# Merging of the per-sequence permutation matmuls into two-sequence matmuls with block layouts, a key-split of the last third-part sum, a reordered vector prologue, and retuned schedule estimates

A Trainium2 kernel in raw Bass, reviewed for correctness before it was run.

## The reference

~~~python
import numpy as np
import jax
import jax.numpy as jnp
def _softmax(x, axis=-1):
    return jax.nn.softmax(x, axis=axis)
def _gelu(x):
    return jax.nn.gelu(x, approximate=True)
def _silu(x):
    return jax.nn.silu(x)
def _sigmoid(x):
    return jax.nn.sigmoid(x)
def _layernorm(x, axis=-1, eps=1e-05):
    m = jnp.mean(x, axis=axis, keepdims=True)
    v = jnp.var(x, axis=axis, keepdims=True)
    return (x - m) / jnp.sqrt(v + eps)
def _scatter_add(tgt, idx, src, axis=0):
    return tgt.at[idx].add(src)
def _segment_sum(src, seg, n):
    return jax.ops.segment_sum(src, seg, n)
kernel_name = 'mk_gnn_preln_d1_gnn_r8_d11a39'
def setup_inputs(seed: int=0):
    np.random.seed(seed)
    _w = jnp.asarray
    def _rec_inputs():
        import jax
        import jax.numpy as jnp
        _gk = jax.random.key(seed)
        x = -0.0005121 + 1.001 * jax.random.normal(jax.random.fold_in(_gk, 1), (6250, 64), jnp.float32)
        src = jax.random.randint(jax.random.fold_in(_gk, 2), (200000,), 0, 6250, jnp.int32)
        dst = jax.random.randint(jax.random.fold_in(_gk, 3), (200000,), 0, 6250, jnp.int32)
        _o = jnp.argsort(dst, stable=True)
        src = src[_o]
        dst = dst[_o]
        edge_type_16 = jax.random.randint(jax.random.fold_in(_gk, 12), (200000,), 0, 16, jnp.int32)
        return (x, src, dst, edge_type_16)
    x, src, dst, edge_type_16 = _rec_inputs()
    def _L0_gnn_setup():
        import jax, jax.numpy as jnp
        import numpy as np
        N_NODES = 6250
        N_EDGES = 100000
        D_IN = 64
        D_OUT = 64
        NUM_RELS = 16
        key = jax.random.key(seed)
        k1, k2, k3, k4, k5 = jax.random.split(key, 5)
        feat = jax.random.normal(k1, (N_NODES, D_IN), dtype=jnp.float32)
        weight = jax.random.normal(k2, (NUM_RELS, D_IN, D_OUT), dtype=jnp.float32) * 0.05
        src = jax.random.randint(k3, (N_EDGES,), 0, N_NODES, dtype=jnp.int32)
        dst = jax.random.randint(k4, (N_EDGES,), 0, N_NODES, dtype=jnp.int32)
        etypes = jax.random.randint(k5, (N_EDGES,), 0, NUM_RELS, dtype=jnp.int32)
        return {'feat': feat, 'weight': weight, 'src': src, 'dst': dst, 'etypes': etypes}
    _L0_gnn_all = _L0_gnn_setup()
    _L0_gnn_in = {k: v for k, v in _L0_gnn_all.items() if k in ('weight',)}
    del _L0_gnn_all
    return {'x': x, 'src': src, 'dst': dst, 'edge_type_16': edge_type_16, 'L0_gnn_weight': _L0_gnn_in['weight']}
def reference(x, src, dst, edge_type_16, L0_gnn_weight):
    import jax
    import jax.numpy as jnp
    def _L0_gnn_ref(feat, weight, src, dst, etypes):
        import jax, jax.numpy as jnp
        import numpy as np
        N_NODES = 6250
        N_EDGES = 100000
        D_IN = 64
        D_OUT = 64
        NUM_RELS = 16
        num_rels = weight.shape[0]
        h_src = feat[src]
        msg = jnp.zeros((h_src.shape[0], weight.shape[2]), dtype=feat.dtype)
        for r in range(num_rels):
            mask = etypes == r
            msg = msg + h_src * mask[:, None].astype(feat.dtype) @ weight[r]
        out = jax.ops.segment_sum(msg, dst, num_segments=feat.shape[0])
        return out
    h = jnp.maximum(_layernorm(x, axis=-1), 0.0)
    x = x + _L0_gnn_ref(h, L0_gnn_weight, src, dst, edge_type_16)
    return x
_drawn_inputs = setup_inputs
def setup_inputs(seed=0):
    import zlib
    import numpy as np
    out = dict(_drawn_inputs(seed))
    spreads = {}
    factors = {}
    for name, (base, spread) in spreads.items():
        noise = np.random.default_rng([zlib.crc32(name.encode()), seed]).standard_normal(out[name].shape)
        drawn = base * np.exp(spread * noise) if base else spread * noise
        out[name] = jnp.asarray(drawn.astype(out[name].dtype))
    for name, factor in factors.items():
        out[name] = (out[name] * factor).astype(out[name].dtype)
    return out
~~~

## The kernel before

This version passed the check below.

Parts that the change does not touch are left out, as marked.

~~~python
import itertools
from contextlib import ExitStack
import numpy as np
import concourse.bass as bass
import concourse.mybir as mybir
F32 = mybir.dt.float32
F16 = mybir.dt.float16
BF16 = mybir.dt.bfloat16
I32 = mybir.dt.int32
ALU = mybir.AluOpType
ACT = mybir.ActivationFunctionType
AX = mybir.AxisListType.X
P = 128
EPS = 1e-5
BANK = 512
def spread(t, n):
    return t.rearrange("p (m o) -> p m o", o=1).to_broadcast([t.shape[0], t.shape[1], n])
def repeat(t, n):
    return t.rearrange("p (o m) -> p o m", o=1).to_broadcast([t.shape[0], n, t.shape[1]])
def gnn_program(nc, x, src, dst, etype, weight, out):
    N, D = x.shape
    E = src.shape[0]
    R = weight.shape[0]
    NT = -(-N // P)
    NLAST = N - (NT - 1) * P
    ROW = 3 * D
    RD = R * D
    assert 2 * D == P and RD == 2 * BANK
    NS, SJ, SQ, SK, SW, GR = 128, 7, 17, 3, 32, 4
    CAP = P // 2
    XC = P // GR
    assert XC == SW
    NPR, PT = NS // 2, 2 * SJ
    NGR = NS // GR
    KR, HCH, GB, MB = 22, ((0, 9), (9, SQ)), -(-SQ // 2), 9
    HPART, HRING = max(high - low for low, high in HCH), 3
    SEDGE = SJ * P
    KEYS = R * SW
    S_END = NS * SEDGE
    PJ, PW, PRING, PHOTS = 6, 32, 8, 6
    PEDGE = PJ * P
    NP = -(-(E - S_END) // PEDGE)
    PREST = E - S_END - (NP - 1) * PEDGE
    PFIRST = (PEDGE - PREST) // P
    PSKIP = PEDGE - PREST - PFIRST * P
    tiles_of = lambda m: range(PFIRST if m == NP - 1 else 0, PJ)
    rows_of = lambda m, j: slice(PSKIP if m == NP - 1 and j == PFIRST else 0, P)
    BCR = 2
    PAIRS = -(-NT // 2)
    TRING = 3
    NFULL = N // NT
    NODD = N - NFULL * NT
    EVEN, PEVEN = NFULL // 16 * 16, (NP - 1) // 16 * 16
    assert NS % GR == 0 and SQ * SK >= NT and NP <= P and NS <= P and NFULL == P - 1 and PSKIP in (0, 32, 64, 96)
    ROUND = 1.5 * 2.0 ** 23
    EARLY, SLOTS = 16, 50
    T_PIECES = 1 + 5 * (PAIRS - 1) + 2 * (NT - 2 * (PAIRS - 1))
    PIECES = T_PIECES + 4
    E_PIECES = 1 + 5 * EARLY
    T_PAIRS = -(-(PIECES - E_PIECES) // SLOTS)
    CHUNKS = [((0, 2), (2, 4), (4, 6), (6, 8), (8, GB)) if n < T_PAIRS else ((0, 3), (3, 6), (6, GB)) for n in range(NPR)]
    STREAM = [(n, c) for n in range(NPR) for c in range(len(CHUNKS[n]))]
    weigh_at = [1 if n >= T_PAIRS else 4 for n in range(NPR)]
    sum_at = (0, 0, 1, 2)
    def sort_pair(n, c, ahead, first, rest):
        if n == 0:
            return first.get(c)
# ... lines 68 to 89 left out
    ET = -(-E // P)
    EREM = E - (ET - 1) * P
    EB = -(-ET // P)
    GST = 8
    GS = ET // GST
    GTAIL = ET - GS * GST
    EBFULL = E // (P * P)
    RESTQ = E // P - EBFULL * P
    gbanks = tuple((b, min(b + 4, EB)) for b in range(0, EB, 4))
    PALL = sum(len(tiles_of(m)) for m in range(NP))
    before = lambda m: m * PJ
    marks, starts, now = [], [], 0.0
    for i, (n, c) in enumerate(STREAM):
        if c == 0:
            starts.append(now)
        now += 0.1
        for b in banks_of(n, c):
            now += 0.082 * SK * min(2, SQ - 2 * b)
            marks.append((now, "gat", n * GB + b + 1))
        now += 0.5 * len(pieces(n, c, range(10)))
        if i:
            now += 0.14
            last_n, last_c = STREAM[i - 1]
            for b in banks_of(last_n, last_c):
                now += 0.214 * (3 if 2 * b + 1 < SQ else 2)
                marks.append((now, "agg", last_n * SQ + min(2 * b + 2, SQ)))
        now += 0.72 * (c == 0 and n > T_PAIRS)
        for us, job, which in ((0.32, permuted, "z"), (0.43, turned, "relT"), (0.3, spilled, "xz"), (0.6, ranked, "ranked")):
            if job(n, c) is not None:
                now += us
                marks.append((now, which, job(n, c) + 1))
        if n >= 2 and n % 2 == 0 and c == weigh_at[n]:
            marks += [(now + 0.95, "mid", n // 2), (now + 1.9, "fl", n // 2)]
            now += 1.9
    starts.append(now)
    FIRST, LAST, LANDED, LEAST = starts[T_PAIRS] - 6.0, now - 24.0, 5.0, 0.6
    marks.sort()
    FETCHES = PALL + NGR
# ... lines 128 to 156 left out
    table = nc.dram_tensor("table", [NT * P * R, D], F32).ap()
    rel_dram = nc.dram_tensor("rel_dram", [NPR * SQ, P], F16).ap()
    ctx = ExitStack()
    sb = lambda name, shape, dt=F32: ctx.enter_context(nc.sbuf_tensor(name, shape, dt))
    sem = lambda name: ctx.enter_context(nc.semaphore(name))
    with ctx:
# ... lines 163 to 168 left out
        hT = sb("hT", [P, 2, P])
        row_idx = sb("row_idx", [P, PJ, NP], I32)
        key_p = sb("key_p", [P, PJ, NP])
        vals = sb("vals", [P, NS, SJ, 4], F16)
        ranges = sb("ranges", [P, PT, SQ], F16)
        ranks = sb("ranks", [P, PT, SQ])
        rank = sb("rank", [P, PT])
        spill_mask = sb("spill_mask", [P, PT], F16)
        spill_rank = sb("spill_rank", [P, NPR, PT])
        spill_hot = sb("spill_hot", [P, PT, XC], F16)
        spill_z = sb("spill_z", [P, 2, 4])
        spill_coef = sb("spill_coef", [P, 2, 4])
        spill_terms = sb("spill_terms", [P, 2, 4])
        spill_sum = sb("spill_sum", [P, 2])
        spill_row = sb("spill_row", [P, 2], I32)
        msg_x = sb("msg_x", [P, 2, D])
        win_x = sb("win_x", [P, 2, GR * SW])
        iota_own = sb("iota_own", [P, GR * SW])
        spreadv = sb("spreadv", [P, PT, 2, SQ], F16)
        z_sb = sb("z_sb", [P, 3, 2, SQ])
        rel_row = sb("rel_row", [SQ, 2, P], F16)
        iota_key = sb("iota_key", [P, R * SW], F16)
        iota_slot = sb("iota_slot", [P, P], F16)
        iota_range = sb("iota_range", [P, SQ], F16)
        iota_win = sb("iota_win", [P, PW])
        node_id = sb("node_id", [P, SK])
# ... lines 195 to 206 left out
        HOTC = HRING * SK * HPART * P // 2
        KHOTC = KR * R * SW // 2
# ... lines 209 to 221 left out
        for name in ("src_p", "typ_p", "dst_p"):
            nat[name] = sb(name, [P, PEDGE])[:, :]
        g_nat = {name: u1[:, i * EB * P:(i + 1) * EB * P] for i, name in enumerate(("src", "typ", "dst", "row", "dstf"))}
        U2 = BCR * SQ * P // 2 + MB * ROW + GR * KEYS + PT * CAP // 2
        u2 = sb("u2", [P, U2])
        a0 = 0
        bc = u2[:, a0:a0 + BCR * SQ * P // 2].bitcast(F16).rearrange("p (b c) -> p b c", b=BCR)
        a0 += BCR * SQ * P // 2
        msg_s = u2[:, a0:a0 + MB * ROW].bitcast(BF16).rearrange("p (b q c) -> p b q c", b=MB, q=2)
        a0 += MB * ROW
        agg = u2[:, a0:a0 + GR * KEYS].rearrange("p (s c) -> p s c", s=GR)
        a0 += GR * KEYS
        slot_hot = u2[:, a0:a0 + PT * CAP // 2].bitcast(F16).rearrange("p (c z) -> p c z", z=CAP)
        u3 = sb("u3", [P, TRING * 2 * RD])
        t_out = u3[:, :].rearrange("p (k t c) -> p k t c", k=TRING, t=2)
        msg_p = u3[:, 0:PRING * PJ * D].rearrange("p (b j d) -> p b j d", b=PRING, j=PJ)
        hot_p = u3[:, PRING * PJ * D:(PRING + PHOTS * PW // D) * PJ * D].rearrange("p (b j w) -> p b j w", b=PHOTS, j=PJ)
        g_row = u2[:, 0:EB * P].bitcast(I32)
        g_key = u2[:, EB * P:2 * EB * P]
        g_msg = u3[:, 0:GST * D].rearrange("p (t d) -> p t d", t=GST)
        g_hot = u3[:, GST * D:GST * D + GST * P].rearrange("p (t w) -> p t w", t=GST)
        g_idx = u3[:, GST * (D + P):GST * (D + P) + GST].bitcast(I32)
        ps = [ctx.enter_context(nc.psum_tensor(f"ps{i}", [P, BANK], F32)) for i in range(8)]
        CH = ((0, 16), (16, 32), (32, NT))
        chunk_of = lambda t: next(c for c, (a, b) in enumerate(CH) if a <= t < b)
        s_x = [sem(f"s_x{c}") for c in range(len(CH))]
        s_w, s_wc = sem("s_w"), sem("s_wc")
# ... lines 249 to 295 left out
        OB = 8
        out_groups = [(a, min(a + OB, NT)) for a in range(0, NT, OB)]
        def store_out(eng, which):
            n = 0
            for g, (a, b) in enumerate(out_groups):
# ... lines 301 to 304 left out
                for low, high in ((0, EVEN), (EVEN, NFULL)):
                    eng.dma_start(there[low:high, a:b, :], res[low:high, a:b, :]).then_inc(s_out[which], 16)
                    n += 16
                there = min(b, NODD)
                if there > a:
                    eng.dma_start(out[NFULL * NT + a:NFULL * NT + there, :].rearrange("(o t) d -> o t d", o=1),
                                  res[NFULL:P, a:there, :]).then_inc(s_out[which], 16)
                    n += 16
            eng.wait_ge(s_out[which], n)
        block = ctx.enter_context(nc.Block())
        @block.sync
        def _(sp):
            def load_x(c):
                a, b = CH[c]
                there = x[0:NFULL * NT, :].rearrange("(p t) d -> p t d", t=NT)
                for low, high in ((0, EVEN), (EVEN, NFULL)):
                    sp.dma_start(x_sb[low:high, a:b, :], there[low:high, a:b, :]).then_inc(s_x[c], 16)
                if a < NODD:
                    there = min(b, NODD)
                    sp.dma_start(x_sb[NFULL:P, a:there, :],
                                 x[NFULL * NT + a:NFULL * NT + there, :].rearrange("(o t) d -> o t d", o=1)).then_inc(s_x[c], 16)
                if b > NODD:
                    a = max(a, NODD)
# ... lines 328 to 337 left out
            def spread_rel(g):
                b = g % BCR
                sp.wait_ge(s_rel[g % 2], 16 * (g // 2 + 1))
                if g >= BCR:
                    sp.wait_ge(s_hot, len(HCH) * (g - BCR + 1))
                row = rel_dram[g * SQ:(g + 1) * SQ, :].rearrange("(o q) z -> o (q z)", o=1)
                sp.dma_start(bc[:, b, :], row.to_broadcast([P, SQ * P])).then_inc(s_bc[b], 16)
            for g in range(2):
                write_rel(g)
# ... lines 347 to 365 left out
        def _(pool):
# ... lines 367 to 404 left out
            def fetch_at_mark():
                (_, which, count), x = fetches.pop(0)
                pool.wait_ge(done[which], count)
                return x
            def fetch_spilled():
# ... lines 410 to 432 left out
            def general(pool):
                pool.wait_ge(s_over, 1)
                for name in ("src", "typ", "dst"):
                    pool.memset(g_nat[name][:, :], 0.0).then_inc(s_gpad, 1)
                pool.wait_ge(s_gE, len(gbanks))
                def gather(s, tiles):
                    pool.wait_ge(s_gix, s + 1)
# ... lines 440 to 451 left out
        def _(act):
# ... lines 453 to 455 left out
            for arr, name, s in ((src, "src_p", s_src_p), (etype, "typ_p", s_typ_p), (dst, "dst_p", s_dst_p)):
                there = arr[S_END:S_END + (NP - 1) * PEDGE].rearrange("(s f) -> s f", s=NP - 1)
                for low, high in ((0, PEVEN), (PEVEN, NP - 1)):
                    act.dma_start(nat[name][low:high, :].bitcast(I32), there[low:high, :]).then_inc(s, 16)
                act.dma_start(nat[name][NP - 1:NP, :].bitcast(I32), arr[E - PEDGE:E].rearrange("(s f) -> s f", s=1)).then_inc(s, 16)
            a, b = CH[0]
# ... lines 462 to 467 left out
            def take_turned(n):
# ... lines 469 to 471 left out
                to = vals[:, :, a:b, (0, 1, 3)[which]]
                act.copy(to, seen).then_inc(s_turned_s, 1)
            def take_piece(k):
                act.wait_ge(s_tpc, k + 1)
                if k >= T_PIECES:
                    r = k - T_PIECES
                    there, a, b = (row_idx, key_p)[r // 2], r % 2 * (PJ // 2), (PJ // 2, PJ)[r % 2]
                    act.copy(there[:, a:b, :], piece_bank(k)[:, 0:(b - a) * NP].rearrange("p (j s) -> p j s", s=NP)).then_inc(s_tev, 1)
                elif turns(k) is not None:
                    i = turns(k)
                    act.copy(hT[0:D * blocks_of(i), i % 2, :], piece_bank(k)[0:D * blocks_of(i), 0:P]).then_inc(s_tev, 1)
                else:
                    i, j = product(k)
                    n = blocks_of(i)
                    if j == 0 and i >= TRING:
                        act.wait_ge(s_tw[i % TRING], 16 * (i // TRING))
                    half, t = j // n, j % n
                    act.copy(t_out[:, i % TRING, t, half * BANK:(half + 1) * BANK], piece_bank(k)[:, :]).then_inc(s_tev, 1)
                    if j == 2 * n - 1:
                        act.wait_ge(s_tev, k + 1)
                        rows = table[:, :].rearrange("(t p r) d -> p t (r d)", t=NT, r=R)[:, 2 * i:2 * i + n, :]
                        act.dma_start(rows, t_out[:, i % TRING, 0:n, :]).then_inc(s_tw[i % TRING], 16)
            def take_z(g):
                act.wait_ge(s_z, g + 1)
                if g >= 3:
                    act.wait_ge(s_khot, (g - 2) * SQ)
                    act.wait_ge(s_relT, g - 2)
                act.copy(z_sb[:, g % 3, :, :].rearrange("p v q -> p (v q)"), ps[6][:, 0:2 * SQ]).then_inc(s_zev, 1)
            def take_rel(g):
                act.wait_ge(s_relT, g + 1)
                if g >= 2:
                    act.wait_ge(s_rel[g % 2], 16 * (g // 2))
                act.copy(rel_row[:, g % 2, :], ps[6][0:SQ, 0:P]).then_inc(s_relrow, 1)
            def take_spilled(g):
                act.wait_ge(s_xz, g + 1)
                w = g // 2
                if w >= 2:
                    act.wait_ge(s_xwin, w - 1)
                act.copy(spill_z[:, w % 2, :], ps[6][:, 480:484]).then_inc(s_xzev, 1)
            take_std(0)
            take_piece(0)
            for i in range(EARLY):
                for j in range(5):
                    take_piece(1 + 5 * i + j)
                if i == 0:
                    for n in range(4):
                        take_turned(n)
                if i == 1:
# ... lines 520 to 528 left out
            def take_messages(n, c):
                for b in banks_of(n, c):
                    u = n * GB + b
                    act.wait_ge(s_gat, u + 1)
                    if u >= MB:
                        last_n, last_b = divmod(u - MB, GB)
                        act.wait_ge(s_agg, last_n * SQ + min(2 * last_b + 2, SQ))
                    width = min(2, SQ - 2 * b)
                    act.copy(msg_s[:, u % MB, 0:width, :].rearrange("p q c -> p (q c)"),
                             ps[gather_bank(u)][:, 0:width * ROW]).then_inc(s_gev, 1)
            def take_sums(n):
                act.wait_ge(s_agg, (n + 1) * SQ)
                g = n // 2
                if g >= 1:
                    act.wait_ge(s_fl, g)
                for a in range(2):
                    act.copy(agg[:, n % 2 * 2 + a, :], ps[3 + a][:, :]).then_inc(s_aev, 1)
            for n, c in STREAM:
                take_messages(n, c)
# ... lines 548 to 562 left out
            def general(act):
                for n, (a, b) in enumerate(gbanks):
                    act.wait_ge(s_gT, n + 1)
                    act.copy(g_row[:, a * P:b * P], ps[n % 4][:, 0:(b - a) * P])
                    act.copy(g_key[:, a * P:b * P], ps[4 + n % 4][:, 0:(b - a) * P]).then_inc(s_gE, 1)
            general_if_over(act, general)
            store_out(act, 1)
        @block.vector
        def _(dve):
# ... lines 572 to 582 left out
            def centre(c):
# ... lines 584 to 586 left out
                ln_step(dve.tensor_scalar(stat_mean[:, a:b], stat_sum[:, a:b], 1.0 / D, None, ALU.mult))
                dve.tensor_tensor(centred[:, a:b, :], x_sb[:, a:b, :], spread(stat_mean[:, a:b], D), ALU.subtract).then_inc(s_cent, 1)
            def variance(c):
                a, b = CH[c]
# ... lines 591 to 595 left out
                dve.tensor_scalar(stat_var[:, a:b], stat_sq[:, a:b], 1.0 / D, EPS, ALU.mult, ALU.add).then_inc(s_var, 1)
            def normalise(c):
                a, b = CH[c]
                dve.wait_ge(s_std, c + 1)
                ln_step(dve.reciprocal(stat_rstd[:, a:b], stat_std[:, a:b]))
                dve.scalar_tensor_tensor(h_sb[:, a:b, :], centred[:, a:b, :], 0.0, spread(stat_rstd[:, a:b], D),
                                         ALU.max, ALU.mult).then_inc(s_h, 1)
            def split(c):
                a, b = CH[c]
                dve.wait_ge(s_h, c + 1)
# ... lines 606 to 617 left out
            step(dve.scalar_tensor_tensor(rel_s, qid_s, float(-SK), rel_s, ALU.mult, ALU.add))
            dve.scalar_tensor_tensor(rel_s, rel_s, float(P), row_s, ALU.mult, ALU.add).then_inc(s_nat_q, 1)
            dve.memset(excess[:, :], -1.0)
            dve.wait_ge(s_dst_s, 16)
            dve.tensor_reduce(min_s[0:NS, :], dst_s.bitcast(I32), AX, ALU.min)
            step(dve.tensor_reduce(max_s[0:NS, :], dst_s.bitcast(I32), AX, ALU.max))
            dve.tensor_scalar(base_s[0:NS, :], min_s[0:NS, :], 0.0, float(N), ALU.max, ALU.min).then_inc(s_base_s, 1)
            dve.scalar_tensor_tensor(excess[0:NS, 0:1], max_s[0:NS, :], float(1 - SW), min_s[0:NS, :], ALU.add, ALU.subtract)
            step(dve.tensor_scalar(dst_s, dst_s.bitcast(I32), min_s[0:NS, :], 1.0, ALU.subtract, ALU.add))
            dve.wait_ge(s_typ_s, 16)
            dve.scalar_tensor_tensor(dst_s, typ_s.bitcast(I32), float(SW), dst_s, ALU.mult, ALU.add).then_inc(s_nat_k, 1)
            def gathered_indices():
                src_p, typ_p, dst_p = (nat[n][0:NP, :] for n in ("src_p", "typ_p", "dst_p"))
                dve.wait_ge(s_dst_p, 48)
                dve.tensor_reduce(min_p[0:NP, :], dst_p.bitcast(I32), AX, ALU.min)
                step(dve.tensor_reduce(max_p[0:NP, :], dst_p.bitcast(I32), AX, ALU.max))
                dve.tensor_scalar(base_p[0:NP, :], min_p[0:NP, :], 0.0, float(N), ALU.max, ALU.min).then_inc(s_base_p, 1)
                dve.scalar_tensor_tensor(excess[0:NP, 1:2], max_p[0:NP, :], float(1 - PW), min_p[0:NP, :], ALU.add, ALU.subtract)
                dve.wait_ge(s_src_p, 48)
# ... lines 637 to 643 left out
            def sort_ranges(g):
                if g == 0:
                    dve.wait_ge(s_const, 8)
                    dve.wait_ge(s_turned_s, 2)
                else:
                    dve.wait_ge(s_vals, g)
                    dve.wait_ge(s_ranked, g)
                qids = vals[:, 2 * g:2 * g + 2, :, 0:1].rearrange("p s j v -> p (s j) v").to_broadcast([P, PT, SQ])
                dve.tensor_tensor(ranges[:, :, :], qids, repeat(iota_range[:, :], PT), ALU.is_equal).then_inc(s_ranges, 1)
            def sort_slots(g):
                dve.wait_ge(s_ranked, g + 1)
                dve.wait_ge(s_ranges, g + 1)
                step(dve.tensor_tensor(ranks[:, :, :], ps[6][:, 0:PT * SQ].rearrange("p (c q) -> p c q", q=SQ), ranges[:, :, :],
                                       ALU.mult))
                step(dve.tensor_reduce(rank[:, :], ranks[:, :, :], AX, ALU.add))
                if g >= 1:
                    dve.wait_ge(s_z, g)
                    dve.wait_ge(s_srank, g)
                dve.tensor_tensor(slot_hot[:, :, :], repeat(iota_slot[:, 0:CAP], PT), spread(rank[:, :], CAP),
                                  ALU.is_equal).then_inc(s_slots, 1)
                dve.tensor_scalar(spill_mask[:, :], rank[:, :], float(CAP), None, ALU.is_ge).then_inc(s_mask, 1)
            def sort_spilled(g):
                dve.wait_ge(s_srank, g + 1)
                dve.wait_ge(s_relrow, g + 1)
                dve.wait_ge(s_mask, g + 1)
                step(dve.scalar_tensor_tensor(spill_rank[:, g, :], ps[6][:, 448:448 + PT], 1.0, spill_mask[:, :], ALU.add, ALU.mult))
                if g >= 1:
                    dve.wait_ge(s_xz, g)
                dve.tensor_tensor(spill_hot[:, :, :], repeat(iota_slot[:, 1:XC + 1], PT), spread(spill_rank[:, g, :], XC),
                                  ALU.is_equal).then_inc(s_shot, 1)
            def spilled_rows(w):
                b = w % 2
                dve.wait_ge(s_xzev, w + 1)
                z = spill_z[:, b, :].rearrange("p (o v) -> p o v", o=1).to_broadcast([P, 2, 4])
                step(dve.tensor_tensor(spill_terms[:, :, :], z, spill_coef[:, :, :], ALU.mult))
                if w >= 2:
                    dve.wait_ge(s_gx[b], 16 * (w // 2))
                    dve.wait_ge(s_fl, w - 1)
                step(dve.tensor_reduce(spill_sum[:, :], spill_terms[:, :, :], AX, ALU.add))
                dve.tensor_copy(spill_row[:, b:b + 1], spill_sum[:, 0:1])
                step(dve.tensor_scalar(win_x[:, b, :], iota_own[:, :], spill_sum[:, 1:2], -1.0, ALU.subtract, ALU.is_equal))
                dve.nop(nofuse=True).then_inc(s_xwin, 1)
            def sort_values(g):
                if g == 0:
                    dve.wait_ge(s_turned_s, 6)
                else:
                    dve.wait_ge(s_z, g)
                each = ranges[:, :, :].rearrange("p c (o q) -> p c o q", o=1).to_broadcast([P, PT, 2, SQ])
                mine = vals[:, 2 * g:2 * g + 2, :, 1::2].rearrange("p s j (v o) -> p (s j) v o", o=1)
                dve.tensor_tensor(spreadv[:, :, :, :], each, mine.to_broadcast([P, PT, 2, SQ]), ALU.mult).then_inc(s_vals, 1)
            centre(1)
            centre(2)
            sort_ranges(0)
            variance(1)
            variance(2)
            sort_slots(0)
            sort_values(0)
            sort_ranges(1)
            relation = vals[:, :, :, 2:3].rearrange("p s j v -> p (s j v)")
            step(dve.tensor_scalar(relation, vals[:, :, :, 3:4].rearrange("p s j v -> p (s j v)"), (SW + 1) / 2, 1.0 / SW,
                                   ALU.subtract, ALU.mult))
            dve.tensor_scalar(relation, relation, ROUND, ROUND, ALU.add, ALU.subtract)
            for i, coefs in enumerate(((SK * P * R, R, 1, 0), (0, 0, -SW, 1))):
                for v, coef in enumerate(coefs):
                    last = dve.memset(spill_coef[:, i, v:v + 1], float(coef))
            step(dve.memset(iota_own[:, :], -1000.0))
            for i in range(GR):
                own = slice(i * XC, (i + 1) * XC)
                last = dve.tensor_copy(iota_own[own, own], iota_win[own, :])
            step(last)
            split(0)
            sort_spilled(0)
            normalise(1)
            normalise(2)
            split(1)
            split(2)
            a, b = CH[2]
            dve.wait_ge(s_rest, 3)
            step(dve.tensor_copy(parts[:, a:b, D:2 * D], centred[:, a:b, :]))
            dve.tensor_tensor(parts[:, a:b, 2 * D:], centred[:, a:b, :], parts[:, a:b, D:2 * D], ALU.subtract).then_inc(s_rest, 1)
            KEYS_AT = (0, 5, 11, SQ)
            added = [0]
            def source_hots(n, c):
                b, part, (low, high) = n % BCR, len(HCH) * n + c, HCH[c]
                dve.wait_ge(s_bc[b], 16 * (n // BCR + 1))
                if part >= HRING:
                    last_n, last_c = divmod(part - HRING, len(HCH))
                    dve.wait_ge(s_gat, GB * last_n + -(-HCH[last_c][1] // 2))
                for k in range(SK):
                    there = min(high, (NT - k + SK - 1) // SK)
                    last = dve.tensor_scalar(hot[:, part % HRING, k, 0:(there - low) * P], bc[:, b, low * P:there * P],
                                             node_id[:, k:k + 1], None, ALU.is_equal)
                last.then_inc(s_hot, 1)
            def key_hots(n, low, high):
                dve.wait_ge(s_zev, n + 1)
                for q in range(low, high):
                    v = n * SQ + q
                    if v >= KR:
                        dve.wait_ge(s_agg, v - KR + 1)
                    dve.tensor_scalar(khot[:, v % KR, :], iota_key[:, :], z_sb[:, n % 3, 1, q:q + 1], None, ALU.is_equal).then_inc(s_khot, 1)
            def gathered_hots(m):
                if m == 0:
                    dve.wait_ge(s_tev, PIECES)
                    for k in range(TRING):
# ... lines 748 to 750 left out
                dve.tensor_tensor(hot_p[:, m % PHOTS, :, :], repeat(iota_win[:, :], PJ), spread(key_p[:, :, m], PW),
                                  ALU.is_equal).then_inc(s_hotp, 1)
            def add_sums(k):
                bank = target_bank(k)
                def add(rows, base, width, at):
                    if added[0]:
                        dve.wait_ge(s_add, added[0])
                    here = accT[rows, bass.ds(base, width)]
                    dve.tensor_tensor(here, here, bank[rows, at], ALU.add).then_inc(s_add, 1)
                    added[0] += 1
                if k == 1:
# ... lines 762 to 832 left out
            def general(dve):
# ... lines 834 to 842 left out
                dve.tensor_copy(g_nat["dstf"], g_nat["dst"].bitcast(I32)).then_inc(s_gprep, 1)
                dve.wait_ge(s_gE, len(gbanks))
                with dve.Fori(0, GS + 1) as s:
                    dve.tensor_copy(g_idx[:, :], g_row[:, bass.ts(s, GST)]).then_inc(s_gix, 1)
                    for w in range(NT):
                        u = s * NT + w
                        step_key = spread(g_key[:, bass.ts(s, GST)], P)
                        dve.scalar_tensor_tensor(g_hot[:, :, :], step_key, float(-w * P), repeat(iota_slot[:, :], GST),
                                                 ALU.add, ALU.is_equal).then_inc(s_goh, 1)
                        dve.wait_ge(s_gmm, u + 1)
                        here = accT[0:D, w * P:(w + 1) * P]
# ... lines 854 to 871 left out
        def _(pe):
            pe.wait_ge(s_id, 2)
            pe.wait_ge(s_wc, 1)
            def piece(k):
# ... lines 876 to 893 left out
                else:
                    i, j = product(k)
                    n = blocks_of(i)
                    pe.wait_ge(s_tev, max(turned_by(i) + 1, k - 4 if k < E_PIECES else 0))
                    half, t = j // n, j % n
                    last = pe.matmul(bank[:, :], hT[t * D:(t + 1) * D, i % 2, :],
# ... lines 900 to 910 left out
            def turn_excess():
                pe.wait_ge(s_excess, 1)
                pe.wait_ge(s_relrow, NPR)
                pe.wait_ge(s_xzev, NGR)
                pe.transpose(ps[6][0:1, 0:P], excess_max[:, :], ident[:, :]).then_inc(s_excessT, 1)
            def sort_ranks(g):
# ... lines 917 to 922 left out
                if g >= 2:
                    pe.wait_ge(s_xzev, g // 2)
                pe.matmul(ps[6][:, 0:PT * SQ], tri[:, :], ranges[:, :, :].rearrange("p c q -> p (c q)"), start=True, stop=False)
                to = ps[6][:, 0:PT * SQ].rearrange("p (s j q) -> p s j q", s=2, j=SJ)
                of = ranges[:, :, :].rearrange("p (s j) q -> p s j q", j=SJ)
                for j in range(SJ - 1):
                    n = SJ - 1 - j
                    earlier = of[:, :, j:j + 1, :].to_broadcast([P, 2, n, SQ])
                    last = pe.matmul(to[:, :, j + 1:, :], ones[:, :], earlier, start=False, stop=j == SJ - 2)
                last.then_inc(s_ranked, 1)
            def sort_permute(g):
                pe.wait_ge(s_slots, g + 1)
                pe.wait_ge(s_vals, g + 1)
                for j in range(SJ):
                    for a in range(2):
                        last = pe.matmul(ps[6][a * CAP:(a + 1) * CAP, 0:2 * SQ], slot_hot[:, a * SJ + j, :],
                                         spreadv[:, a * SJ + j, :, :].rearrange("p v q -> p (v q)"), start=j == 0, stop=j == SJ - 1)
                last.then_inc(s_z, 1)
            def rank_spilled(g):
                pe.wait_ge(s_zev, g + 1)
                pe.wait_ge(s_mask, g + 1)
                pe.matmul(ps[6][:, 448:448 + PT], tri[:, :], spill_mask[:, :], start=True, stop=False)
                to = ps[6][:, 448:448 + PT].rearrange("p (s j) -> p s j", j=SJ)
                of = spill_mask[:, :].rearrange("p (s j) -> p s j", j=SJ)
                for j in range(SJ - 1):
                    n = SJ - 1 - j
                    last = pe.matmul(to[:, :, j + 1:], ones[:, :], of[:, :, j:j + 1].to_broadcast([P, 2, n]), start=False,
                                     stop=j == SJ - 2)
                last.then_inc(s_srank, 1)
            def permute_spilled(g):
                pe.wait_ge(s_shot, g + 1)
                pe.wait_ge(s_relrow, g + 1)
                if g >= 2:
                    pe.wait_ge(s_xzev, g // 2)
                for j in range(SJ):
                    for a in range(2):
                        at = (g % 2 * 2 + a) * XC
                        last = pe.matmul(ps[6][at:at + XC, 480:484], spill_hot[:, a * SJ + j, :], vals[:, 2 * g + a, j, :],
                                         start=j == 0, stop=j == SJ - 1)
                last.then_inc(s_xz, 1)
            def sort_turn(g):
                pe.wait_ge(s_zev, g + 1)
                pe.transpose(ps[6][0:SQ, 0:P], z_sb[:, g % 3, 0, :], ident[:, :]).then_inc(s_relT, 1)
            piece(0)
            for i in range(EARLY):
                for j in range(5):
                    piece(1 + 5 * i + j)
                if i == 0:
                    pe.wait_ge(s_nat_q, 1)
                    for n in range(4):
                        turn_s(n)
                if i == 1:
                    pe.wait_ge(s_nat_k, 1)
                    turn_s(4)
                    turn_s(5)
                if i == 3:
                    sort_ranks(0)
                if i == 5:
                    sort_permute(0)
                if i == 6:
                    rank_spilled(0)
                    sort_turn(0)
                if i == 8:
                    permute_spilled(0)
                if i == 9:
                    sort_ranks(1)
            def gather(n, c):
                if n == T_PAIRS and c == 0:
                    pe.wait_ge(s_tev, PIECES)
                for q in ranges_of(n, c):
                    u = n * GB + q // 2
                    part = len(HCH) * n + (q >= HCH[1][0])
                    at = q - HCH[part % 2][0]
                    if at == 0:
                        pe.wait_ge(s_hot, part + 1)
                    if q % 2 == 0 and gather_before(u) >= 0:
                        pe.wait_ge(s_gev, gather_before(u) + 1)
                    there = ps[gather_bank(u)][:, q % 2 * ROW:(q % 2 + 1) * ROW]
# ... lines 1001 to 1004 left out
                        pe.wait_ge(s_rest, 4)
                    for t in blocks:
                        last = pe.matmul(there, hot[:, part % HRING, t - q * SK, at * P:(at + 1) * P], parts[:, t, :],
                                         start=t == blocks[0], stop=t == blocks[-1])
                    if q % 2 == 1 or q == SQ - 1:
                        last.then_inc(s_gat, 1)
            def sum_sorted(n, c):
                if n >= 1 and c == 0:
                    pe.wait_ge(s_aev, 2 * n)
                def sums(q, part, half):
                    u, v = n * GB + q // 2, n * SQ + q
                    for a in range(2):
                        rows = slice(a * CAP, (a + 1) * CAP)
                        last = pe.matmul(ps[3 + a][half * D:(half + 1) * D, :], msg_s[rows, u % MB, q % 2, part * D:(part + 1) * D],
                                         khot[rows, v % KR, :], start=q == 0 and part < 2,
                                         stop=(q, part) in ((SQ - 1, 1), (SQ - 1, 2)))
                    return last
                for b in banks_of(n, c):
                    both = range(2 * b, min(2 * b + 2, SQ))
                    pe.wait_ge(s_gev, n * GB + b + 1)
                    for q in both:
                        pe.wait_ge(s_khot, n * SQ + q + 1)
                        sums(q, 0, 0)
                        sums(q, 1, 1)
                    for q in both:
                        sums(q, 2, q % 2).then_inc(s_agg, 1)
            def weigh(g):
                k = g + 1
                pe.wait_ge(s_aev, (g + 1) * GR)
                if added_by(k - 2) > 0:
                    pe.wait_ge(s_add, added_by(k - 2))
                pe.wait_ge(s_gx[g % 2], 16 * (g // 2 + 1))
                pe.wait_ge(s_xwin, g + 1)
                for r in range(R):
                    half, first = r % 2, r < 2
                    last = pe.matmul(target_bank(k)[half * D:(half + 1) * D, 0:GR * SW], w_cat[:, r, :], agg[:, :, r * SW:(r + 1) * SW],
                                     start=first, stop=r >= R - 2)
                    if r == R // 2 - 1:
                        last.then_inc(s_mid_fl, 1)
# ... lines 1044 to 1087 left out
            def general(pe):
                pe.wait_ge(s_gprep, 1)
                for n, (a, b) in enumerate(gbanks):
# ... lines 1091 to 1093 left out
                    last.then_inc(s_gT, 1)
                pe.wait_ge(s_gE, len(gbanks))
                def supertile(s, tiles):
                    for k in range(tiles):
# ... lines 1098 to 1118 left out
def kernel(x, src, dst, edge_type_16, L0_gnn_weight):
# ... lines 1120 to 1124 left out
    aps = [nc.dram_tensor(name, a.shape, mybir.dt.from_np(a.dtype), kind="ExternalInput").ap()
           for name, a in arrays.items()]
    out = nc.dram_tensor("out", arrays["x"].shape, F32, kind="ExternalOutput").ap()
# ... lines 1128 to 1131 left out
~~~

## The change

The sort step handles two edge sequences at a time. The change lays `slot_hot` and `spill_hot` out so that one matmul per `j` permutes both sequences, keeping only the matching block of each result. `take_z` picks the two diagonal blocks, and for spilled edges `spill_coef` zeroes the block that belongs to the other sequence. The unpaired last range splits its third-part sum by key over both halves of the bank. `split(0)` and the layer-norm of chunks 1 and 2 move earlier in the vector prologue, and the time model follows the cheaper steps.

~~~diff
--- before.py
+++ after.py
@@ -110,12 +110,12 @@
         if i:
             now += 0.14
             last_n, last_c = STREAM[i - 1]
             for b in banks_of(last_n, last_c):
-                now += 0.214 * (3 if 2 * b + 1 < SQ else 2)
+                now += 0.214 * (3 if 2 * b + 1 < SQ else 1.5)
                 marks.append((now, "agg", last_n * SQ + min(2 * b + 2, SQ)))
         now += 0.72 * (c == 0 and n > T_PAIRS)
-        for us, job, which in ((0.32, permuted, "z"), (0.43, turned, "relT"), (0.3, spilled, "xz"), (0.6, ranked, "ranked")):
+        for us, job, which in ((0.22, permuted, "z"), (0.4, turned, "relT"), (0.31, spilled, "xz"), (0.45, ranked, "ranked")):
             if job(n, c) is not None:
                 now += us
                 marks.append((now, which, job(n, c) + 1))
         if n >= 2 and n % 2 == 0 and c == weigh_at[n]:
@@ -174,12 +174,12 @@
         ranks = sb("ranks", [P, PT, SQ])
         rank = sb("rank", [P, PT])
         spill_mask = sb("spill_mask", [P, PT], F16)
         spill_rank = sb("spill_rank", [P, NPR, PT])
-        spill_hot = sb("spill_hot", [P, PT, XC], F16)
-        spill_z = sb("spill_z", [P, 2, 4])
-        spill_coef = sb("spill_coef", [P, 2, 4])
-        spill_terms = sb("spill_terms", [P, 2, 4])
+        spill_hot = sb("spill_hot", [P, SJ, 2 * XC], F16)
+        spill_z = sb("spill_z", [P, 2, 8])
+        spill_coef = sb("spill_coef", [P, 2, 8])
+        spill_terms = sb("spill_terms", [P, 2, 8])
         spill_sum = sb("spill_sum", [P, 2])
         spill_row = sb("spill_row", [P, 2], I32)
         msg_x = sb("msg_x", [P, 2, D])
         win_x = sb("win_x", [P, 2, GR * SW])
@@ -230,9 +230,9 @@
         msg_s = u2[:, a0:a0 + MB * ROW].bitcast(BF16).rearrange("p (b q c) -> p b q c", b=MB, q=2)
         a0 += MB * ROW
         agg = u2[:, a0:a0 + GR * KEYS].rearrange("p (s c) -> p s c", s=GR)
         a0 += GR * KEYS
-        slot_hot = u2[:, a0:a0 + PT * CAP // 2].bitcast(F16).rearrange("p (c z) -> p c z", z=CAP)
+        slot_hot = u2[:, a0:a0 + PT * CAP // 2].bitcast(F16).rearrange("p (j z) -> p j z", j=SJ)
         u3 = sb("u3", [P, TRING * 2 * RD])
         t_out = u3[:, :].rearrange("p (k t c) -> p k t c", k=TRING, t=2)
         msg_p = u3[:, 0:PRING * PJ * D].rearrange("p (b j d) -> p b j d", b=PRING, j=PJ)
         hot_p = u3[:, PRING * PJ * D:(PRING + PHOTS * PW // D) * PJ * D].rearrange("p (b j w) -> p b j w", b=PHOTS, j=PJ)
@@ -495,9 +495,12 @@
                 act.wait_ge(s_z, g + 1)
                 if g >= 3:
                     act.wait_ge(s_khot, (g - 2) * SQ)
                     act.wait_ge(s_relT, g - 2)
-                act.copy(z_sb[:, g % 3, :, :].rearrange("p v q -> p (v q)"), ps[6][:, 0:2 * SQ]).then_inc(s_zev, 1)
+                for a in range(2):
+                    rows = slice(a * CAP, (a + 1) * CAP)
+                    act.copy(z_sb[rows, g % 3, :, :].rearrange("p v q -> p (v q)"),
+                             ps[6][rows, a * 2 * SQ:(a + 1) * 2 * SQ]).then_inc(s_zev, 1)
             def take_rel(g):
                 act.wait_ge(s_relT, g + 1)
                 if g >= 2:
                     act.wait_ge(s_rel[g % 2], 16 * (g // 2))
@@ -506,9 +509,9 @@
                 act.wait_ge(s_xz, g + 1)
                 w = g // 2
                 if w >= 2:
                     act.wait_ge(s_xwin, w - 1)
-                act.copy(spill_z[:, w % 2, :], ps[6][:, 480:484]).then_inc(s_xzev, 1)
+                act.copy(spill_z[:, w % 2, :], ps[6][:, 480:488]).then_inc(s_xzev, 1)
             take_std(0)
             take_piece(0)
             for i in range(EARLY):
                 for j in range(5):
@@ -649,8 +652,13 @@
                     dve.wait_ge(s_vals, g)
                     dve.wait_ge(s_ranked, g)
                 qids = vals[:, 2 * g:2 * g + 2, :, 0:1].rearrange("p s j v -> p (s j) v").to_broadcast([P, PT, SQ])
                 dve.tensor_tensor(ranges[:, :, :], qids, repeat(iota_range[:, :], PT), ALU.is_equal).then_inc(s_ranges, 1)
+            def placed(hots, first, ranks, n):
+                there = hots[:, :, :].rearrange("p j (a z) -> p a j z", a=2)
+                places = iota_slot[:, first:first + n].rearrange("p (a j z) -> p a j z", a=1, j=1).to_broadcast([P, 2, SJ, n])
+                mine = ranks.rearrange("p (a j z) -> p a j z", j=SJ, z=1).to_broadcast([P, 2, SJ, n])
+                return dve.tensor_tensor(there, places, mine, ALU.is_equal)
             def sort_slots(g):
                 dve.wait_ge(s_ranked, g + 1)
                 dve.wait_ge(s_ranges, g + 1)
                 step(dve.tensor_tensor(ranks[:, :, :], ps[6][:, 0:PT * SQ].rearrange("p (c q) -> p c q", q=SQ), ranges[:, :, :],
@@ -658,24 +666,22 @@
                 step(dve.tensor_reduce(rank[:, :], ranks[:, :, :], AX, ALU.add))
                 if g >= 1:
                     dve.wait_ge(s_z, g)
                     dve.wait_ge(s_srank, g)
-                dve.tensor_tensor(slot_hot[:, :, :], repeat(iota_slot[:, 0:CAP], PT), spread(rank[:, :], CAP),
-                                  ALU.is_equal).then_inc(s_slots, 1)
+                placed(slot_hot, 0, rank[:, :], CAP).then_inc(s_slots, 1)
                 dve.tensor_scalar(spill_mask[:, :], rank[:, :], float(CAP), None, ALU.is_ge).then_inc(s_mask, 1)
             def sort_spilled(g):
                 dve.wait_ge(s_srank, g + 1)
                 dve.wait_ge(s_relrow, g + 1)
                 dve.wait_ge(s_mask, g + 1)
                 step(dve.scalar_tensor_tensor(spill_rank[:, g, :], ps[6][:, 448:448 + PT], 1.0, spill_mask[:, :], ALU.add, ALU.mult))
                 if g >= 1:
                     dve.wait_ge(s_xz, g)
-                dve.tensor_tensor(spill_hot[:, :, :], repeat(iota_slot[:, 1:XC + 1], PT), spread(spill_rank[:, g, :], XC),
-                                  ALU.is_equal).then_inc(s_shot, 1)
+                placed(spill_hot, 1, spill_rank[:, g, :], XC).then_inc(s_shot, 1)
             def spilled_rows(w):
                 b = w % 2
                 dve.wait_ge(s_xzev, w + 1)
-                z = spill_z[:, b, :].rearrange("p (o v) -> p o v", o=1).to_broadcast([P, 2, 4])
+                z = spill_z[:, b, :].rearrange("p (o v) -> p o v", o=1).to_broadcast([P, 2, 8])
                 step(dve.tensor_tensor(spill_terms[:, :, :], z, spill_coef[:, :, :], ALU.mult))
                 if w >= 2:
                     dve.wait_ge(s_gx[b], 16 * (w // 2))
                     dve.wait_ge(s_fl, w - 1)
@@ -698,24 +704,26 @@
             variance(2)
             sort_slots(0)
             sort_values(0)
             sort_ranges(1)
+            split(0)
+            normalise(1)
+            normalise(2)
             relation = vals[:, :, :, 2:3].rearrange("p s j v -> p (s j v)")
             step(dve.tensor_scalar(relation, vals[:, :, :, 3:4].rearrange("p s j v -> p (s j v)"), (SW + 1) / 2, 1.0 / SW,
                                    ALU.subtract, ALU.mult))
             dve.tensor_scalar(relation, relation, ROUND, ROUND, ALU.add, ALU.subtract)
-            for i, coefs in enumerate(((SK * P * R, R, 1, 0), (0, 0, -SW, 1))):
-                for v, coef in enumerate(coefs):
-                    last = dve.memset(spill_coef[:, i, v:v + 1], float(coef))
+            step(dve.memset(spill_coef[:, :, :], 0.0))
+            for a in range(GR):
+                own = slice(a * XC, (a + 1) * XC)
+                for i, v, coef in ((0, 0, SK * P * R), (0, 1, R), (0, 2, 1), (1, 2, -SW), (1, 3, 1)):
+                    dve.memset(spill_coef[own, i, a % 2 * 4 + v:a % 2 * 4 + v + 1], float(coef))
             step(dve.memset(iota_own[:, :], -1000.0))
             for i in range(GR):
                 own = slice(i * XC, (i + 1) * XC)
                 last = dve.tensor_copy(iota_own[own, own], iota_win[own, :])
             step(last)
-            split(0)
             sort_spilled(0)
-            normalise(1)
-            normalise(2)
             split(1)
             split(2)
             a, b = CH[2]
             dve.wait_ge(s_rest, 3)
@@ -734,9 +742,9 @@
                     last = dve.tensor_scalar(hot[:, part % HRING, k, 0:(there - low) * P], bc[:, b, low * P:there * P],
                                              node_id[:, k:k + 1], None, ALU.is_equal)
                 last.then_inc(s_hot, 1)
             def key_hots(n, low, high):
-                dve.wait_ge(s_zev, n + 1)
+                dve.wait_ge(s_zev, 2 * (n + 1))
                 for q in range(low, high):
                     v = n * SQ + q
                     if v >= KR:
                         dve.wait_ge(s_agg, v - KR + 1)
@@ -932,15 +940,15 @@
                 last.then_inc(s_ranked, 1)
             def sort_permute(g):
                 pe.wait_ge(s_slots, g + 1)
                 pe.wait_ge(s_vals, g + 1)
+                values = spreadv[:, :, :, :].rearrange("p (a j) v q -> p a j (v q)", j=SJ)
                 for j in range(SJ):
-                    for a in range(2):
-                        last = pe.matmul(ps[6][a * CAP:(a + 1) * CAP, 0:2 * SQ], slot_hot[:, a * SJ + j, :],
-                                         spreadv[:, a * SJ + j, :, :].rearrange("p v q -> p (v q)"), start=j == 0, stop=j == SJ - 1)
+                    last = pe.matmul(ps[6][:, 0:4 * SQ].rearrange("p (a c) -> p a c", a=2), slot_hot[:, j, :], values[:, :, j, :],
+                                     start=j == 0, stop=j == SJ - 1)
                 last.then_inc(s_z, 1)
             def rank_spilled(g):
-                pe.wait_ge(s_zev, g + 1)
+                pe.wait_ge(s_zev, 2 * (g + 1))
                 pe.wait_ge(s_mask, g + 1)
                 pe.matmul(ps[6][:, 448:448 + PT], tri[:, :], spill_mask[:, :], start=True, stop=False)
                 to = ps[6][:, 448:448 + PT].rearrange("p (s j) -> p s j", j=SJ)
                 of = spill_mask[:, :].rearrange("p (s j) -> p s j", j=SJ)
@@ -953,16 +961,15 @@
                 pe.wait_ge(s_shot, g + 1)
                 pe.wait_ge(s_relrow, g + 1)
                 if g >= 2:
                     pe.wait_ge(s_xzev, g // 2)
+                at = g % 2 * 2 * XC
                 for j in range(SJ):
-                    for a in range(2):
-                        at = (g % 2 * 2 + a) * XC
-                        last = pe.matmul(ps[6][at:at + XC, 480:484], spill_hot[:, a * SJ + j, :], vals[:, 2 * g + a, j, :],
-                                         start=j == 0, stop=j == SJ - 1)
+                    last = pe.matmul(ps[6][at:at + 2 * XC, 480:488].rearrange("p (a v) -> p a v", a=2), spill_hot[:, j, :],
+                                     vals[:, 2 * g:2 * g + 2, j, :], start=j == 0, stop=j == SJ - 1)
                 last.then_inc(s_xz, 1)
             def sort_turn(g):
-                pe.wait_ge(s_zev, g + 1)
+                pe.wait_ge(s_zev, 2 * (g + 1))
                 pe.transpose(ps[6][0:SQ, 0:P], z_sb[:, g % 3, 0, :], ident[:, :]).then_inc(s_relT, 1)
             piece(0)
             for i in range(EARLY):
                 for j in range(5):
@@ -981,11 +988,11 @@
                     sort_permute(0)
                 if i == 6:
                     rank_spilled(0)
                     sort_turn(0)
-                if i == 8:
+                if i == 11:
                     permute_spilled(0)
-                if i == 9:
+                if i == 12:
                     sort_ranks(1)
             def gather(n, c):
                 if n == T_PAIRS and c == 0:
                     pe.wait_ge(s_tev, PIECES)
@@ -1010,25 +1017,28 @@
                         last.then_inc(s_gat, 1)
             def sum_sorted(n, c):
                 if n >= 1 and c == 0:
                     pe.wait_ge(s_aev, 2 * n)
-                def sums(q, part, half):
+                def sums(q, part, half, keys=slice(0, KEYS)):
                     u, v = n * GB + q // 2, n * SQ + q
                     for a in range(2):
                         rows = slice(a * CAP, (a + 1) * CAP)
-                        last = pe.matmul(ps[3 + a][half * D:(half + 1) * D, :], msg_s[rows, u % MB, q % 2, part * D:(part + 1) * D],
-                                         khot[rows, v % KR, :], start=q == 0 and part < 2,
-                                         stop=(q, part) in ((SQ - 1, 1), (SQ - 1, 2)))
+                        last = pe.matmul(ps[3 + a][half * D:(half + 1) * D, keys], msg_s[rows, u % MB, q % 2, part * D:(part + 1) * D],
+                                         khot[rows, v % KR, keys], start=q == 0 and part < 2, stop=(q, part) == (SQ - 1, 2))
                     return last
                 for b in banks_of(n, c):
                     both = range(2 * b, min(2 * b + 2, SQ))
                     pe.wait_ge(s_gev, n * GB + b + 1)
                     for q in both:
                         pe.wait_ge(s_khot, n * SQ + q + 1)
                         sums(q, 0, 0)
                         sums(q, 1, 1)
-                    for q in both:
-                        sums(q, 2, q % 2).then_inc(s_agg, 1)
+                    if len(both) == 2:
+                        for q in both:
+                            sums(q, 2, q % 2).then_inc(s_agg, 1)
+                    else:
+                        sums(q, 2, 0, slice(0, KEYS // 2))
+                        sums(q, 2, 1, slice(KEYS // 2, KEYS)).then_inc(s_agg, 1)
             def weigh(g):
                 k = g + 1
                 pe.wait_ge(s_aev, (g + 1) * GR)
                 if added_by(k - 2) > 0:
~~~

## The check

The check is the build for the chip, then a run in the instruction-level simulator with its race detector on. The run must end, and the outputs must be finite and agree with the reference within bounds. The ways it can end:

A. it passes
B. a data race: two accesses to the same memory (SBUF, PSUM or DRAM) that nothing orders, a PSUM bank conflict among them
C. a semaphore race: a wait that different increments can meet, or an increment or clear that is not ordered with a wait and can change what the wait sees
D. deadlock or hang: instructions wait on each other for ever, whether the build finds the cycle, the simulator stops, or the run times out
E. NaN or inf turns up in an output or on the way
F. wrong values: finite, but they differ from the reference by more than the check allows
G. a read of memory that was never written or still holds another tile's data, or an access out of bounds
H. the build refuses the kernel: no space, an operand or instruction that the hardware rules do not allow, or a check of the builder such as low-precision accumulation
I. the chip stops the program with an error

## The review, before the run

**`s_zev` counts.** `take_z` now increments twice per pair, so pair g is complete at 2(g+1). All three visible waits follow: `key_hots` uses `2 * (n + 1)`, `rank_spilled` and `sort_turn` use `2 * (g + 1)`. Both increments come from ACT in order, so only the second copy can meet the wait. A stale wait in omitted PE code such as `sort_ranks` would be weaker, but `sort_turn` has already waited for the full count on the same queue.

**Bank `ps[6]`, columns 0:68.** `sort_permute` now also writes 34:68.
- The earlier reader there is DVE's rank multiply over 0:238, which precedes `s_slots`, and PE waits for `s_slots`.
- Row a·64+z with column block a is exactly what `take_z` copies.
- The next PE writer waits for both copies.

**Columns 480:488.**
- Ranks stay at 448:462, so nothing overlaps.
- Even g fills rows 0–63 and odd g fills rows 64–127, so `take_spilled` reads only written cells.
- Reuse is held by `s_xzev, g // 2`.
- Start flags of groups in between clear bits and leave data, as before.

**Layouts.**
- `slot_hot` holds 7·128 = 896 F16 values, the old 14·64.
- `placed` gives out [P,2,7,n], with places broadcast over two unit dimensions and ranks split as a·7+j. That is three free dimensions, the same as `sort_values` already uses.
- `values[:, :, j, :]` is [P,2,34] against an output of [P,2,34].
- `vals[:, 2g:2g+2, j, :]` is [P,2,4] against [64,2,4].
- Output rows start at 0 or 64 for 64 rows, which is legal.

**Spill decode.** Row block b of the four holds sequence b%2 of its pair, and the coefficients sit at `a % 2 * 4 + v`. The values 6144, 16, 1 and −32, 1 match the old table. The other block holds finite F16 values times 0. The zero memset is stepped before the 20 small memsets overwrite it, and later steps cover their readers. Partition starts 0/32/64/96 with 32 rows are allowed.

**Last range in `sum_sorted`.** SQ = 17, so q = 16 is alone. Keys 0:256 go to half 0 and keys 256:512 to half 1. The halves are summed by the stacked `w_cat`, so each key still gets the third part once. There is one `s_agg` increment for q = 16, after both calls, so the total stays 17 per sequence pair. Some columns now never see `stop=True`. `sort_ranks` already leaves columns unstopped before DVE reads them, and that version passed.

**Prologue order.**
- `split(0)` needs only `s_h` ≥ 1.
- `normalise(1)` and `normalise(2)` wait on `s_std` from ACT. Previously they ran after `sort_spilled(0)`, so they now lose its waits on PE and ACT.
- PE needs chunk 1 of h (tiles 16–31) by pair 8, so ACT must already issue `take_std(1)` before that in the passing version.
- `permute_spilled(0)` at i == 11 waits for `sort_spilled(0)`, which itself waits for i == 6 work. A cycle would need `take_std(2)` on ACT at i ≥ 12, which is unlikely.
- Edge inputs turned by PE were already waited for by `s_turned_s, 6`, so earlier h writes cannot meet those reads.
- `s_rest` and `s_h` still count up in chunk order.
- `permute_spilled(0)` still precedes `sort_ranks(1)` (11, then 12).

**Reuse.** `spill_hot` is rewritten after `s_xz, g`. `slot_hot` and `spreadv` are rewritten after `s_z, g`. `z_sb` is a ring of three, guarded by `s_khot` and `s_relT`. `spill_z` is guarded by `s_xwin`.

**Space.** Three tiles grow by 32 bytes per partition each, 96 bytes in all.

**Least trusted place.** The changed time constants move the marks that Pool waits on in `fetch_at_mark`. A fetch placed after its PE consumer would hang. The counts behind each mark are unchanged. The shift is a fraction of a microsecond per pair, while the 5 µs `LANDED` constant suggests some slack. The placing code is not fully visible.

Chances: A 0.86, B 0.03, C 0.01, D 0.04, E 0.005, F 0.025, G 0.01, H 0.015, I 0.005.

Forecast: A

## The result

The version passed the check. It also gave the right result on a Trainium2 chip.

## Which parts matter

Each of these was run through the same check:

- the change without its part at lines 738 to 964 (from `dve.wait_ge(s_zev, n + 1)`) of the kernel before: was refused by the build ("AssertionError: matmul output partition dimension mismatch: expected 128 (lhsT free dimension), but got 64 /   line 1139, in kernel: gnn_program(nc, *aps, out) /   line 879, in gnn_program: @block.tensor")
- the change without its part at lines 985 to 1030 (from `if i == 8:`) of the kernel before: passed the check

## Why

**Diagonal blocks of `sort_permute`.** One matmul per `j` now multiplies `slot_hot[:, j, :]` (two 64-slot halves) by `values[:, :, j, :]` (two 34-column blocks). Row a·64+z of column block a is the old result, and the other two blocks mix sequences. `take_z` copies `ps[6][rows, a * 2 * SQ:(a + 1) * 2 * SQ]`, so only the matching blocks leave the bank. The same columns for both halves would have given wrong values for the second sequence (not run).

**Counts on `s_zev`.** `take_z` makes two increments per pair, and the visible waits in `key_hots`, `rank_spilled` and `sort_turn` ask for 2·(n+1) or 2·(g+1). With the old counts, pair 0 would pass after the first copy. PE could then write bank 6 while ACT still read rows 64–127, and `key_hots` could read the unwritten half of `z_sb`. For pair 1 the old count of 2 would already be met by pair 0. No run isolates this. The run that kept the old waits also kept the old matmuls, and the build stopped it first.

**Layout and matmul belong together.** That run reports "expected 128 (lhsT free dimension), but got 64". `slot_hot` is now 7 × 128, so the old 64-row output cannot take its slice. The matmuls therefore have to change with the layout.

**Spilled edges.** Rows 0–63 of columns 480:488 come from even g and rows 64–127 from odd g, so the copy of all 128 rows reads written cells. By the Trainium skill's PSUM page, start flags of groups in between clear bits and leave the data. `spill_coef` is zeroed, then filled at `a % 2 * 4 + v`, so each 32-row block weighs its own sequence and multiplies the other's finite values by 0. Filling only columns 0–3 would decode odd sequences from the wrong block (not run).

**The key split.** For the unpaired range q = 16, keys 0:256 of part 2 go to half 0 and 256:512 to half 1. Part 2 went to either half already by `q % 2`, so its sum is unchanged apart from the order of addition, and `s_agg` still gains 17 per pair. The run without this part and without the moves to `i == 11` and `i == 12` passed too, so none of these is needed to pass the check.

**Prologue order.** On DVE, `normalise(2)` now stands before `sort_spilled(0)`. PE's `permute_spilled(0)` waits for `s_shot` from the latter, so PE now depends on ACT's standard deviation of chunk 2. A cycle would need ACT to reach that step only behind PE work after the permute. The same run kept the new DVE order with the permute at `i == 8` and still ended, so the cycle is absent even there. Moving the permute to 11 is slack.

**Not settled.** The new time constants steer `fetch_at_mark`. Both the full version and the second run passed with them, so the resulting order holds, but the placing code is not fully printed and its margin is unknown. No run isolates the coefficients or the block selection. No run shows whether the change gains speed.

## On a chip

The chip gave the right result, as reported. One point a simulator pass would leave open is that some columns of `ps[3]` and `ps[4]` no longer see `stop=True`; the Trainium skill's PSUM page states that the last-matmul flag was measured to have no effect on hardware. Nothing shown gives the number of chip runs or the time taken.

## The review in hindsight

The forecast of A was right. What decided it was the pairing of two increments in `take_z` with the doubled waits, the diagonal blocks taken from `ps[6]`, and the observation that part 2 may go to either half. The point about missing `stop` flags was closed well by `sort_ranks`, which already leaves columns unstopped before DVE reads them.

One step was left softer than the rest: "A cycle would need `take_std(2)` on ACT at i ≥ 12, which is unlikely." The review found the right new dependence but could not place that ACT step, which lies in code left out of the print. The run with `i == 8` kept closes it more strongly than the estimate did. The time constants, named as the least trusted place, turned out harmless in both passing runs.

## What to carry to other kernels

When two small matmuls are merged into one that also computes unwanted cross blocks, check that every reader leaves those blocks out, or weighs them by zero while their values are finite, and that the operand layout and output rows change together; here the new layout with the old matmuls was refused by the build. When one copy becomes two with an increment each, recount every wait on that semaphore. When work moves earlier in one engine's queue, trace which other engine's later step now depends on it, because that is where a cycle could form.
